# A change to a kernel

A Trainium2 kernel in raw Bass for eight cores. Each change is traced through the code before it is run; then its result is given, and at the end why.

## The inputs

From the reference program:

~~~python
kernel_name = 'mk_macaron_d2_jaxref_r8_dd94d2'
~~~

The reference program's inputs, by name, type and shape, before any split over the cores:

~~~text
L0_attn_x_bld: float32 [16, 512, 128]
L0_attn_Wq: float32 [128, 16, 64]
L0_attn_Wkv_down: float32 [128, 32]
L0_attn_Wk_up: float32 [32, 16, 64]
L0_attn_Wv_up: float32 [32, 16, 64]
L0_attn_Wout: float32 [16, 64, 128]
L0_ffn_gate_w: float32 [128, 8]
L0_ffn_gate_b: float32 [8]
L0_ffn_expert_w: float32 [8, 128, 128]
L0_ffn_expert_b: float32 [8, 128]
L1_attn_w_qkv: float32 [128, 3072]
L1_attn_w_out: float32 [1024, 128]
L1_attn_b_out: float32 [128]
L1_attn_w_th: float32 [16, 16]
L1_ffn_prototypes: float32 [32, 128]
L1_ffn_B: float32 [32, 16, 128]
L1_ffn_A: float32 [32, 128, 16]
L1_ffn_bias: float32 [32, 128]
L1_ffn_temp: float32 []
~~~

## The kernel

This version passes the check below. Parts that the changes do not touch are left out, as marked.

~~~python
import concourse.bass as bass
from concourse import mybir
from contextlib import ExitStack
F32 = mybir.dt.float32
BF16 = mybir.dt.bfloat16
F32R = mybir.dt.float32r
ALU = mybir.AluOpType
ACT = mybir.ActivationFunctionType
AX = mybir.AxisListType
P = 128
CORES = 8
NB, L, D = 16 // CORES, 512, 128
NT = L // P
H, HD = 16, 64
# ... lines 15 to 18 left out
LD = 32
NPROTO, RANK = 32, 16
NR = NPROTO * RANK
# ... lines 22 to 32 left out
def keep_warm(nc, m, bank, n):
    for _ in range(n):
        nc.tensor.matmul(bank[:, 0:P], m.ident[:, :], m.ident[:, :], start=True, stop=True)
class Signal:
    def __init__(self, nc, name, per=1):
        self.sem, self.per = nc.alloc_semaphore(name), per
    def at(self, use, k=None):
        return use * self.per + (self.per if k is None else k)
class Chain(Signal):
# ... lines 42 to 46 left out
class Side:
# ... lines 48 to 62 left out
class Norm:
# ... lines 64 to 80 left out
    def vector_sums(self, dve, u):
        nc = self.nc
        dve.wait_ge(self.bn_done.sem, self.bn_done.at(u))
        nc.vector.tensor_tensor(self.sums[:, 0, :], self.st[:, :, 1], self.st[:, :, 4], ALU.add)
        nc.vector.tensor_tensor(self.sums[:, 1, :], self.st[:, :, 1], self.st[:, :, 4], ALU.subtract)
        nc.vector.scalar_tensor_tensor(self.sums[:, 2, :], self.st[:, :, 2], EPS * D, self.st[:, :, 5],
                                       ALU.add, ALU.add).then_inc(self.sums_done.sem, 1)
# ... lines 88 to 93 left out
    def vector_var(self, dve, u):
        nc = self.nc
        dve.wait_ge(self.diff_done.sem, self.diff_done.at(u))
        nc.vector.scalar_tensor_tensor(self.var_eps[:, :], self.sums[:, 2, :], 1.0 / D, self.sums[:, 3, :],
                                       ALU.mult, ALU.add).then_inc(self.stats_done.sem, 1)
# ... lines 99 to 128 left out
class MoeHead:
    LOW_AT, HIGH_AT, LOW_OUT, HIGH_OUT, PAIR_AT, ADD_AT = (27, 41, 52, 56), (34, 40, 47, 54), (29, 46, 53, 57), (34, 40, 47, 56), (41, 43, 56, 57), (57, 57, 62, 62)
class Moe:
    TICKS = 65
    WARM = (1, 1, 5, 2)
    LOW_AT, HIGH_AT, LOW_OUT, HIGH_OUT, PAIR_AT, ADD_AT = (26, 44, 50, 59), (33, 41, 47, 55), (31, 46, 54, 61), (37, 44, 49, 55), (43, 51, 53, 59), (48, 53, 59, 64)
    def __init__(self, nc, sb, m):
# ... lines 136 to 141 left out
        self.wT = sb("moe_wT", [P, P])
# ... lines 143 to 149 left out
        self.wt_ps, self.wt_sb, self.bias_ps = s("weightsT"), s("weightsT_copied"), s("bias_product")
        self.y_low, self.y_high = s("low_experts", NT), s("high_experts", NT)
        self.parts, self.pairs, self.summed, self.done = s("parts", NT), s("pairs_summed", NT), s("parts_summed", NT), s("x_added", NT)
        self.gate = Chain(nc, "moe_gate_steps", 5)
        self.mix = Chain(nc, "moe_mix_steps", 4 * NT + 1)
    def on(self, use):
        return MoeHead if use == 0 else self
    def mixed(self, use, k):
        return self.mix.at(use, 4 * (k + 1) + (k > 0))
    def vector(self, dve):
        nc, m, norm = self.nc, self.m, self.norm
        lg, ex, small, w, gate, mix = self.lg, self.ex, self.small, self.w, self.gate, self.mix
        def add_low(use, b, k, e):
            if e == 0:
                dve.wait_ge(self.y_low.sem, self.y_low.at(use, k + 1))
            xk = m.x[:, b * NT + k, :]
            if mix.count:
                dve.wait_ge(mix.sem, mix.count)
            nc.vector.scalar_tensor_tensor(xk, m.side[0][:, e * D:(e + 1) * D], w[:, k, e:e + 1], xk,
                                           ALU.mult, ALU.add).then_inc(mix.sem, 1)
            mix.step()
        def tick(use, b, t):
            if t == 0:
# ... lines 173 to 175 left out
                else:
                    dve.wait_ge(self.done.sem, self.done.at(use - 1))
# ... lines 178 to 203 left out
            elif t == 25:
                dve.wait_ge(gate.sem, gate.step())
                nc.vector.tensor_reduce(small[:, 3, :], lg[:, :, :], AX.X, ALU.add).then_inc(gate.sem, 1)
# ... lines 207 to 214 left out
            for k in range(NT):
                if t == self.on(use).LOW_OUT[k]:
# ... lines 217 to 219 left out
                elif self.on(use).LOW_OUT[k] < t < self.on(use).LOW_OUT[k] + 4:
                    add_low(use, b, k, t - self.on(use).LOW_OUT[k])
            if t == 38:
# ... lines 223 to 225 left out
                nc.vector.tensor_tensor(xb, xb, m.side[0].rearrange("p (k o) -> p k o", o=D), ALU.add).then_inc(mix.sem, 1)
                mix.step()
        return tick
    def scalar(self, act):
# ... lines 230 to 241 left out
        def tick(use, b, t):
# ... lines 243 to 250 left out
            elif t == 31:
                act.wait_ge(self.wt_ps.sem, self.wt_ps.at(use))
                nc.scalar.copy(self.wT[:, :], m.side[1][:, 0:P]).then_inc(self.wt_sb.sem, 1)
            for k in range(NT):
                if t == self.on(use).HIGH_OUT[k]:
                    part_high(use, k, (4, 5))
                elif t == self.on(use).HIGH_OUT[k] + 1:
                    part_high(use, k, (6, 7))
        return tick
    def pool(self, pool):
        nc, m = self.nc, self.m
        def add_pairs(use, k):
            q = k % 2
            pool.wait_ge(self.parts.sem, self.parts.at(use, k + 1))
            nc.gpsimd.tensor_tensor(self.sum2[:, q], self.part[:, q, 0:2], self.part[:, q, 2:4], ALU.add).then_inc(self.pairs.sem, 1)
            pool.wait_ge(self.pairs.sem, self.pairs.at(use, k + 1))
            if k == 0 and use:
                pool.wait_ge(self.done.sem, self.done.at(use - 1))
            nc.gpsimd.tensor_tensor(self.total[:, k], self.sum2[:, q, 0], self.sum2[:, q, 1], ALU.add).then_inc(self.summed.sem, 1)
        def add_high(use, b, k):
            pool.wait_ge(self.mix.sem, self.mixed(use, k) + (k == 0))
            pool.wait_ge(self.summed.sem, self.summed.at(use, k + 1))
            xk = m.x[:, b * NT + k, :]
            nc.gpsimd.tensor_tensor(xk, xk, self.total[:, k], ALU.add).then_inc(self.done.sem, 1)
        def tick(use, b, t):
            if t == 5:
                self.norm.pool_rstd(pool, use)
            for k in range(NT):
                if t == self.on(use).PAIR_AT[k]:
                    add_pairs(use, k)
                if t == self.on(use).ADD_AT[k]:
                    add_high(use, b, k)
        return tick
    def tensor(self, pe):
        nc, m, norm = self.nc, self.m, self.norm
        def experts(k, half, signal):
            nc.tensor.matmul(m.side[half], self.xnT[:, k * P:(k + 1) * P], m.expert_w[:, half * L:(half + 1) * L],
                             start=True, stop=True).then_inc(signal.sem, 1)
        def tick(use, b, t):
            if t == 12:
                if use in m.side_free_for_moe:
                    pe.wait_ge(*m.side_free_for_moe[use])
                norm.tensor(pe, use, m.side[0])
            elif t == 16:
                pe.wait_ge(norm.out.sem, norm.out.at(use))
                if use == 0:
                    pe.wait_ge(*m.gate_loaded)
                nc.tensor.matmul(m.side[1][:, 0:NT * NE].rearrange("p (k e) -> p k e", e=NE), m.ident[:, :], bc(m.gate_b[:, :], 1, NT),
                                 start=True, stop=False, skip_group_check=True)
                for k in range(NT):
                    last = nc.tensor.matmul(m.side[1][:, k * NE:(k + 1) * NE], self.xnT[:, k * P:(k + 1) * P],
                                            m.gate_w[:, :], start=False, stop=(k == NT - 1), skip_group_check=True)
                last.then_inc(self.logits.sem, 1)
            elif t == 29:
                pe.wait_ge(self.w_done.sem, self.w_done.at(use))
                nc.tensor.transpose(m.side[1][:, 0:P], self.w[:, :, :].rearrange("p k e -> p (k e)"),
                                    m.ident[:, :]).then_inc(self.wt_ps.sem, 1)
            elif t == 36:
                pe.wait_ge(self.wt_sb.sem, self.wt_sb.at(use))
                pe.wait_ge(self.mix.sem, self.mixed(use, 0))
                if use == 0:
                    pe.wait_ge(m.expert_b_loaded, 16 * NT)
                nc.tensor.matmul(m.side[0], self.wT[:, :], m.expert_b[:, :, :].rearrange("p k o -> p (k o)"),
                                 start=True, stop=True).then_inc(self.bias_ps.sem, 1)
            for k in range(NT):
                if t == self.on(use).LOW_AT[k]:
                    if k:
                        pe.wait_ge(self.mix.sem, self.mixed(use, k - 1) + (k == 1))
                    else:
                        keep_warm(nc, m, m.side[0], self.WARM[use])
                        if use == 0:
                            pe.wait_ge(*m.first_loaded)
                    experts(k, 0, self.y_low)
                if t == self.on(use).HIGH_AT[k]:
                    if k:
                        pe.wait_ge(self.parts.sem, self.parts.at(use, k))
                    else:
# ... lines 328 to 333 stand in the diff
    WEIGH_AT, DOWN_AT, TURN_AT, BACK_AT, UP_AT = (42, 48, 52, 56), (36, 46, 48, 54), (47, 50, 55, 57), (45, 60, 62, 63), (56, 58, 61, 62)
    def __init__(self, nc, sb, m):
        self.nc, self.m = nc, m
        self.norm = Norm(nc, sb, m, "proto")
        t = lambda name: sb("proto_" + name, [P, NT, NPROTO])
        self.x2 = sb("proto_x2", [P, NT])
        self.d2, self.eq, self.rest, self.key = t("d2"), t("eq"), t("rest"), t("key")
        self.first, self.second, self.w = t("first"), t("second"), t("w")
        self.dist = sb("proto_dist", [P, 2, NT])
        self.small = sb("proto_small", [P, 10, NT])
        self.wT = sb("proto_wT", [P, P])
        self.hw = sb("proto_hw", [P, 2, NPROTO, RANK])
        self.hwT = sb("proto_hwT", [P, NR // P, L])
        self.squares_out = self.hwT[:, 0, :].rearrange("p (k d) -> p k d", d=D)
        self.xnT = sb("proto_xnT", [P, L])
        s = lambda name, per=1: Signal(nc, "proto_" + name, per)
        self.cross, self.sq, self.pair_done, self.dist_done = s("cross_products"), s("xn_squares"), s("two_smallest"), s("distances")
        self.gap, self.e_done, self.w_done = s("distance_gap"), s("second_exp"), s("weights")
# ... lines 352 to 363 stand in the diff
        nc, m, norm = self.nc, self.m, self.norm
        d2, eq, key, first, second, small, top = self.d2, self.eq, self.key, self.first, self.second, self.small, self.top
        def smallest(value, onehot, at, done, i):
            v, kmax = small[:, at, :], small[:, at + 1, :]
            dve.wait_ge(top.sem, top.step()) if i else None
            if i == 0:
                nc.vector.tensor_reduce(v, value, AX.X, ALU.min).then_inc(top.sem, 1)
            elif i == 1:
                nc.vector.tensor_tensor(eq[:, :, :], value, bc(v, 2, NPROTO), ALU.is_equal).then_inc(top.sem, 1)
            elif i == 2:
                nc.vector.tensor_tensor(key[:, :, :], eq[:, :, :], bc(m.rank_back[:, :], 1, NT), ALU.mult).then_inc(top.sem, 1)
            elif i == 3:
                nc.vector.tensor_reduce(kmax, key[:, :, :], AX.X, ALU.max).then_inc(top.sem, 1)
            else:
                nc.vector.tensor_tensor(onehot, key[:, :, :], bc(kmax, 2, NPROTO), ALU.is_equal).then_inc(done.sem, 1)
        def weigh(use, k):
            dve.wait_ge(self.h.sem, self.h.at(use, k + 1))
            if k >= 2:
                dve.wait_ge(self.ht.sem, self.ht.at(use, k - 1))
            nc.vector.tensor_tensor(self.hw[:, k % 2], self.down_bank(use, k).rearrange("p (n r) -> p n r", r=RANK),
                                    bc(self.w[:, k, :], 2, RANK), ALU.mult).then_inc(self.hw_done.sem, 1)
        def add(use, b):
            dve.wait_ge(self.o.sem, self.o.at(use))
            xb = m.x[:, b * NT:(b + 1) * NT, :]
            nc.vector.tensor_tensor(xb, xb, m.side[0].rearrange("p (k o) -> p k o", o=D), ALU.add).then_inc(self.done.sem, 1)
        def tick(use, b, t):
            if t == 0:
                if use and use != self.LAST:
                    dve.wait_ge(self.done.sem, self.done.at(use - 1))
                dve.wait_ge(*m.x_for_proto[use])
                norm.vector_partials(use, b, (NT - 1,) if use == self.LAST else (0, 1))
            elif t == 1:
                if use != self.LAST:
                    norm.vector_partials(use, b, (2, 3))
            elif t == 2:
                norm.vector_sums(dve, use)
            elif t == 3:
                norm.vector_mean(dve, use)
            elif t == 4:
                norm.vector_var(dve, use)
            elif t in (9, 10):
                norm.vector_apply(dve, use, b, ((0, 1), (2, 3))[t - 9])
                if t == 10 and use == self.LAST:
                    add(use - 1, b - 1)
            elif 20 <= t < 25:
                if t == 20:
                    dve.wait_ge(self.near.sem, self.near.at(use))
                    top.begin(use)
                smallest(d2[:, :, :], first[:, :, :], 0, top, t - 20)
            elif t == 25:
                dve.wait_ge(top.sem, top.step())
                nc.vector.scalar_tensor_tensor(self.rest[:, :, :], first[:, :, :], BIG, d2[:, :, :], ALU.mult, ALU.add).then_inc(top.sem, 1)
            elif 26 <= t < 31:
                if t == 26:
                    dve.wait_ge(top.sem, top.step())
                smallest(self.rest[:, :, :], second[:, :, :], 2, self.pair_done, t - 26)
            elif t == 34:
                dve.wait_ge(self.dist_done.sem, self.dist_done.at(use))
                nc.vector.tensor_tensor(small[:, 4, :], self.dist[:, 1, :], self.dist[:, 0, :], ALU.subtract).then_inc(self.gap.sem, 1)
            elif t == 37:
                dve.wait_ge(self.pair_done.sem, self.pair_done.at(use))
                dve.wait_ge(self.e_done.sem, self.e_done.at(use))
                nc.vector.tensor_scalar(small[:, 6, :], small[:, 5, :], 2.0, 2.0, ALU.mult, ALU.add).then_inc(top.sem, 1)
            elif t == 38:
                nc.vector.tensor_tensor(second[:, :, :], second[:, :, :], bc(small[:, 5, :], 2, NPROTO), ALU.mult).then_inc(top.sem, 1)
            elif t == 39:
                dve.wait_ge(top.sem, top.step())
                nc.vector.reciprocal(small[:, 7, :], small[:, 6, :]).then_inc(top.sem, 1)
            elif t == 40:
                dve.wait_ge(top.sem, top.step())
                nc.vector.tensor_tensor(first[:, :, :], first[:, :, :], second[:, :, :], ALU.add).then_inc(top.sem, 1)
                top.step()
# ... lines 436 to 447 stand in the diff
        def square(use, ks):
            for k in ks:
                last = nc.scalar.activation(self.squares_out[:, k, :], self.norm.xn[:, k, :], ACT.Square,
                                            accum_out=self.x2[:, k:k + 1])
            if k == NT - 1:
                last.then_inc(self.sq.sem, 1)
        def tick(use, b, t):
            if t in (11, 12) and use != self.LAST:
                act.wait_ge(self.norm.xn_done.sem, self.norm.xn_done.at(use))
                square(use, ((0, 1), (2, 3))[t - 11])
            elif t == 14:
                if use == self.LAST:
                    act.wait_ge(self.norm.xn_done.sem, self.norm.xn_done.at(use))
                    act.wait_ge(self.o.sem, self.o.at(use - 1))
                    square(use, (0,))
                self.norm.scalar(act, use, self.norm_bank(use), self.xnT[:, :])
                if use == self.LAST:
                    square(use, (1, 2, 3))
            elif t == 18:
                act.wait_ge(self.sq.sem, self.sq.at(use))
                act.wait_ge(self.cross.sem, self.cross.at(use))
                for k in range(NT):
                    last = nc.scalar.activation(self.d2[:, k, :], m.side[1][:, k * NPROTO:(k + 1) * NPROTO], ACT.Relu,
                                                bias=self.x2[:, k:k + 1], scale=-2.0)
                last.then_inc(self.near.sem, 1)
            elif t == 35:
                act.wait_ge(self.gap.sem, self.gap.at(use))
                nc.scalar.activation(self.small[:, 5, :], self.small[:, 4, :], ACT.Exp, scale=m.neg_inv_t[:, 0:1]).then_inc(self.e_done.sem, 1)
# ... lines 476 to 483 stand in the diff
        return tick
    def pool(self, pool):
        nc, m = self.nc, self.m
        def tick(use, b, t):
            if t == 5:
                self.norm.pool_rstd(pool, use)
            elif t == 22:
                pool.wait_ge(self.top.sem, self.top.at(use, 1))
                nc.gpsimd.tensor_tensor(self.dist[:, 0, :], self.small[:, 0, :], m.half[:, 0, :], ALU.pow)
            elif t == 29:
                pool.wait_ge(self.top.sem, self.top.at(use, 7))
                nc.gpsimd.tensor_tensor(self.dist[:, 1, :], self.small[:, 2, :], m.half[:, 1, :], ALU.pow).then_inc(self.dist_done.sem, 1)
        return tick
    def tensor(self, pe):
        nc, m, norm = self.nc, self.m, self.norm
        def down(use, k):
            if k and use != self.LAST:
                pe.wait_ge(self.hw_done.sem, self.hw_done.at(use, k))
            nc.tensor.matmul(self.down_bank(use, k), self.xnT[:, k * P:(k + 1) * P], m.BT[:, :, :].rearrange("p c r -> p (c r)"),
                             start=True, stop=True).then_inc(self.h.sem, 1)
        def turn(use, k):
            pe.wait_ge(self.hw_done.sem, self.hw_done.at(use, k + 1))
# ... lines 506 to 517 stand in the diff
                last = nc.tensor.matmul(m.side[0][:, k * D:(k + 1) * D], self.hwT[:, q, k * P:(k + 1) * P], m.AT[:, q, :],
                                        start=False, stop=(k == NT - 1 and q == NR // P - 1), skip_group_check=True)
            if k == NT - 1:
                last.then_inc(self.o.sem, 1)
        def tick(use, b, t):
            if t == 12:
                norm.tensor(pe, use, self.norm_bank(use))
            elif t == 16:
                pe.wait_ge(norm.out.sem, norm.out.at(use))
                nc.tensor.matmul(m.side[1][:, 0:P].rearrange("p (k n) -> p k n", n=NPROTO), m.ident[:, :], bc(m.proto_sq[:, :], 1, NT),
                                 start=True, stop=False, skip_group_check=True)
                for k in range(NT):
                    last = nc.tensor.matmul(m.side[1][:, k * NPROTO:(k + 1) * NPROTO], self.xnT[:, k * P:(k + 1) * P],
# ... lines 531 to 555 stand in the diff
    WARM_FIRST, WARM = 9, (5, 3, 4, 0, 0, 6, 8, 0, 3, 0, 2)
    ACT_AT = (18, 27, 28, 28, 31, 36, 36, 49, 57, 58, 65)
    def __init__(self, nc, m, a, latent, weights):
        self.nc, self.m, self.a, self.weights = nc, m, a, weights
        sem = lambda name: nc.alloc_semaphore("prep_" + name)
        self.cleared, self.filled, self.ident_ready = sem("cleared"), sem("filled"), sem("ident_ready")
        self.causal_ready, self.rows_cleared = sem("masks_causal"), sem("masks_cleared")
        self.window_steps, self.masks_ready = sem("window_steps"), sem("masks_ready")
        self.made, self.copied = sem("made"), sem("copied")
        self.first_loaded, self.latent_loaded, self.proto_loaded = sem("first_weights_loaded"), sem("latent_weights_loaded"), sem("proto_weights_loaded")
        p = latent.p[:, :, :, :].rearrange("p u j k -> p (u j k)")
        pT = latent.pT[:, :, :, :].rearrange("p u k q -> p (u k q)")
        at = 0
        def carve(flat, rows, n):
            nonlocal at
            at += n
            return flat[0:rows, at - n:at]
        self.wq0 = carve(p, P, NC * P).rearrange("p (c n) -> p c n", c=NC)
        self.wku = carve(p, LD, NC * P).rearrange("p (c n) -> p c n", c=NC)
        self.wvu = carve(p, LD, NC * P).rearrange("p (c n) -> p c n", c=NC)
        self.wo0 = carve(p, P, NC * D).rearrange("p (c n) -> p c n", c=NC)
        self.T0q = carve(p, P, NC * P).rearrange("p (c n) -> p c n", c=NC)
        self.T0k = carve(p, P, NC * LD).rearrange("p (c n) -> p c n", c=NC)
        self.T0v = carve(p, P, NC * LD).rearrange("p (c n) -> p c n", c=NC)
        self.Bn = carve(p, P, NR).rearrange("p (c n) -> p c n", n=P)
        at = 0
        self.An = carve(pT, P, NR)
        self.protos = carve(pT, NPROTO, P)
        self.causal = carve(pT, P, P)
        self.window = carve(pT, P, 2 * HG * KW).rearrange("p (a h k) -> p a h k", a=2, h=HG)
        self.back = carve(pT, P, NPROTO).bitcast(mybir.dt.int32)
        self.gate_loaded = nc.alloc_semaphore("prep_gate_weights_loaded")
        self.gate_loads = [
            (m.gate_w[:, :], a["gate_w"]),
            (m.gate_b[:, :], a["gate_b"].partition_broadcast(P)),
        ]
        self.first_loads = [
            (m.expert_w[:, :].rearrange("d (e o) -> d e o", o=D), a["expert_w"].rearrange("e d o -> d e o")),
        ]
        self.latent_loads = [
            (self.wq0.rearrange("p c n -> p (c n)"), a["Wq0"].rearrange("d h k -> d (h k)")),
            (self.wku.rearrange("p c n -> p (c n)"), a["Wk_up"].rearrange("d h k -> d (h k)")),
            (self.wvu.rearrange("p c n -> p (c n)"), a["Wv_up"].rearrange("d h k -> d (h k)")),
            (self.wo0, a["Wout0"].rearrange("h k o -> (h k) o").rearrange("(c p) o -> p c o", p=P)),
            (m.Wdown[:, :].rearrange("d (r c) -> d r c", c=LD), bc(a["Wkv_down"], 1, HG)),
        ]
        self.proto_loads = [
            (self.protos, a["prototypes"]),
            (self.Bn, a["Bf"].rearrange("n r i -> (n r) i").rearrange("(c p) i -> p c i", p=P)),
            (self.An.rearrange("o (n r) -> o n r", r=RANK), a["Af"].rearrange("n o r -> o n r")),
# ... lines 606 to 611 left out
        self.proto_transposes = [(m.protoT[:, :], [self.protos], self.all_proto),
                                 (m.BT[:, :, :], [self.Bn[:, c, :] for c in range(NR // P)], self.all_proto),
                                 (m.AT[:, :, :], [self.An[:, c * P:(c + 1) * P] for c in range(NR // P)], self.all_proto)]
# ... lines 615 to 618 left out
    def bank(self, n):
        return self.m.main[n % len(self.m.main)]
    def sync(self, sp):
        m, a = self.m, self.a
        x_view = lambda b: a["x_in"][b].rearrange("(k p) d -> p k d", p=P)
        sp.dma_start(m.x[:, 0:NT, :], x_view(0)).then_inc(m.x_loaded[0], 16)
        for dst, src in self.gate_loads:
            sp.dma_start(dst, src).then_inc(self.gate_loaded, 16)
        for dst, src in self.first_loads:
            sp.dma_start(dst, src).then_inc(self.first_loaded, 16)
        for dst, src in self.latent_loads:
            sp.dma_start(dst, src).then_inc(self.latent_loaded, 16)
        sp.wait_ge(self.cleared, 2)
        for k in range(NT):
            sp.dma_start(m.expert_b[32 * k:32 * k + NE, k, :], a["expert_b"]).then_inc(m.expert_b_loaded, 16)
        for b in range(1, NB):
            sp.dma_start(m.x[:, b * NT:(b + 1) * NT, :], x_view(b)).then_inc(m.x_loaded[b], 16)
        for dst, src in self.proto_loads:
            sp.dma_start(dst, src).then_inc(self.proto_loaded, 16)
        for dst, src in self.weights.loads(a):
            sp.dma_start(dst, src).then_inc(self.weights.loaded.sem, 16)
        for k in range(NT):
            sp.dma_start(m.proto_b[32 * k:32 * k + NPROTO, k, :], a["bias1"]).then_inc(m.proto_b_loaded, 16)
    def pool(self, pool, side):
# ... lines 643 to 646 left out
        nc.gpsimd.memset(m.proto_b[:, :, :], 0.0).then_inc(self.cleared, 1)
# ... lines 648 to 681 left out
    def scalar(self, act, side):
        nc, m = self.nc, self.m
        def copy_transposes(n, group):
            dst, srcs, _ = group
            act.wait_ge(self.made, n + 1)
            rows = sum(x.shape[0] for x in srcs)
            src = self.bank(n)[:, 0:rows]
# ... lines 689 to 695 left out
        def copy_outputs(n, s):
            act.wait_ge(self.made, n + 1)
            for j in (s, s + 2):
                rows = slice(j * LD, (j + 1) * LD)
                last = nc.scalar.copy(m.Wvo0[rows, :, :], self.bank(n)[rows, :].rearrange("p (g o) -> p g o", o=D))
# ... lines 701 to 714 left out
    def tensor(self, pe, side):
        nc, m = self.nc, self.m
        def free(n):
            if n >= len(m.main):
                pe.wait_ge(self.copied, n - len(m.main) + 1)
            return self.bank(n)
        def transpose(n, group):
            _, srcs, loaded = group
            bank, rows = free(n), srcs[0].shape[0]
            keep_warm(nc, m, bank, self.WARM[n])
            pe.wait_ge(*loaded)
            for j, src in enumerate(srcs):
                last = nc.tensor.transpose(bank[:, j * rows:(j + 1) * rows], src, m.ident[0:rows, 0:rows])
            last.then_inc(self.made, 1)
        def queries(n, s):
            k, bank = slice(s * HD, (s + 1) * HD), free(n)
            keep_warm(nc, m, bank, self.WARM[n])
# ... lines 732 to 735 left out
        def outputs(n, s):
            k, bank = slice(s * HD, (s + 1) * HD), free(n)
            keep_warm(nc, m, bank, self.WARM[n])
# ... lines 739 to 745 left out
        keep_warm(nc, m, self.bank(0), self.WARM_FIRST)
# ... lines 747 to 760 left out
class Weights:
# ... lines 762 to 782 left out
    def needs(self, n):
        kind, w, q = self.GROUPS[n]
        if kind == "VO":
            return 1 + self.GROUPS.index(("T", 0, q))
        return 1 + self.GROUPS.index(("T", 0, 4)) if kind == "first" else 0
# ... lines 788 to 840 left out
class Fold:
# ... lines 842 to 853 left out
    def vector(self, dve):
        nc, m = self.nc, self.m
        def tick(use, b, t):
            x, y = m.temp[:, 0:1], m.temp[:, 1:2]
            if t == 0:
                dve.wait_ge(*m.weights_loaded)
                dve.wait_ge(*m.prepared)
                nc.vector.tensor_reduce(m.row_mask[:, :], m.ident[:, :].rearrange("p (g l) -> p l g", l=DL),
                                        AX.X, ALU.add).then_inc(self.mask_done.sem, 1)
# ... lines 863 to 880 left out
    def tensor(self, pe):
        nc, m = self.nc, self.m
        def mix(n):
# ... lines 884 to 888 left out
            nc.tensor.matmul(m.side[(n + 1) % 2], m.kron[:, :, :].rearrange("p h l -> p (h l)"),
                             m.rows[:, n * L:(n + 1) * L], start=True, stop=True).then_inc(self.products.sem, 1)
        def tick(use, b, t):
# ... lines 892 to 895 left out
            elif t in self.MIX_AT:
                mix(self.MIX_AT.index(t))
        return tick
    def scalar(self, act):
        nc, m = self.nc, self.m
        def tick(use, b, t):
# ... lines 902 to 904 left out
            elif t == self.IN_AT:
                act.wait_ge(self.rows_out.sem, 16)
                act.dma_start(m.rows[:, :], self.per_g.rearrange("g (l e) o -> (g l) (e o)", l=DL)).then_inc(self.rows_in.sem, 16)
# ... lines 908 to 910 left out
            elif t - 1 in self.MIX_AT:
                n = self.MIX_AT.index(t - 1)
# ... lines 913 to 923 left out
class Latent:
    NU = NT * NG
    UNITS = NB * NU
# ... lines 927 to 935 left out
    WARM = (3, 7)
# ... lines 937 to 970 left out
    def allocate(self, sb):
        self.norm = Norm(self.nc, sb, self.m, "latent")
        self.xnT = sb("latent_xnT", [P, NB, L])
# ... lines 974 to 976 left out
        self.latS = sb("latent_stack", [P, NB, L], F32R)
        self.lat = sb("lat", [P, NB, NT, LD])
# ... lines 979 to 984 left out
        self.psS, self.psJ = self.m.main[0:self.SBANKS], self.m.main[self.SBANKS:6]
# ... lines 986 to 988 left out
        before = sum(1 + (v % NT >= 2) for v in range(u))
# ... lines 990 to 1012 left out
    def made(self, n):
        return self.FIRST.index(n) + 1 if n in self.FIRST else n + 1
# ... lines 1015 to 1027 left out
    def bank(self, job):
        return self.psJ[self.jobs.index(job) % len(self.psJ)]
# ... lines 1030 to 1033 left out
    def freed(self, job):
        kind, b, n = job
        if kind == "turn":
            dve = self.by_dve(job)
            return self.back[dve].sem, self.copies(dve, self.turn_jobs.index(job) + 1)
# ... lines 1039 to 1045 left out
    def vector(self, dve, side):
# ... lines 1047 to 1071 left out
        def copy_back(jobs):
            for job in jobs:
                if self.by_dve(job):
                    _, u, k = job
                    dve.wait_ge(self.turned.sem, self.turn_jobs.index(job) + 1)
                    nc.vector.tensor_copy(self.pT[:, u % 2, k, :], self.bank(job)).then_inc(self.back[True].sem, 1)
        def add(outs):
            for job in outs:
# ... lines 1080 to 1082 left out
                nc.vector.tensor_tensor(xq, xq, self.bank(job)[:, 0:D], ALU.add).then_inc(self.added.sem, 1)
        dve.wait_ge(m.moe.done.sem, m.moe.done.at(0))
# ... lines 1085 to 1094 left out
        for s in range(self.STEPS):
            m.side_steps(side, s)
            for slot in range(self.SLOTS):
# ... lines 1098 to 1100 left out
                if slot == self.DVE_ADD:
                    add(self.outs(s - 5))
# ... lines 1103 to 1111 left out
                if (s, slot) == self.NORM_STATS:
                    dve.wait_ge(m.moe.done.sem, m.moe.done.at(1))
# ... lines 1114 to 1118 left out
    def scalar(self, act, side):
# ... lines 1120 to 1138 left out
        def copy_back(jobs):
            for job in jobs:
                if not self.by_dve(job):
                    _, u, k = job
                    act.wait_ge(self.turned.sem, self.turn_jobs.index(job) + 1)
# ... lines 1144 to 1200 left out
    def sync(self, sp):
        for group in range(1, NB * NG):
            b, g = divmod(group, NG)
            i = group % 2
            if group >= 2:
                sp.wait_ge(self.scores.sem, self.packs_through((group - 1) * NT - 1, HG))
            sp.wait_ge(self.high.sem, self.high.at(b, self.raised(g + 2)))
            for r in range(self.COPIES):
                if r == 2:
                    sp.wait_ge(self.low.sem, self.low.at(b, self.made(g + 2)))
                for j in range(HG):
                    sp.dma_start(self.qS[r * LD:(r + 1) * LD, i, j, :].bitcast(F32),
                                 (self.qh if r < 2 else self.ql)[j * LD:(j + 1) * LD, i, :].bitcast(F32)).then_inc(self.stacked.sem, 16)
    def tensor(self, pe, side):
# ... lines 1215 to 1222 left out
        def turn_norm(b):
            bank = take(("norm", b, 0))
            keep_warm(nc, m, bank, self.WARM[b])
# ... lines 1226 to 1238 left out
        def score(u, beat):
# ... lines 1240 to 1250 left out
            for j in range(j0, j1):
                nc.tensor.matmul(bank[:, j - j0, :], self.qS[:, (b * NG + g) % 2, j, qb * P:(qb + 1) * P], self.latS[:, b, 0:(qb + 1) * P],
                                 start=True, stop=False, skip_group_check=True)
                last = nc.tensor.matmul(bank[:, j - j0, qb * P:(qb + 1) * P], m.identb[:, :], m.causal[:, :], start=False, stop=True,
                                        skip_group_check=True)
# ... lines 1256 to 1314 left out
class Local:
    WB = P // QW
    KEYS = 2 * QW
    UNITS = NB * NW
# ... lines 1319 to 1326 left out
    WARM = (0, 0)
# ... lines 1328 to 1361 left out
    def allocate(self, sb):
        self.norm = Norm(self.nc, sb, self.m, "local")
        self.xnT = sb("local_xnT", [P, NB, QW + L])
        self.kwin = sb("kwin", [P, NB, NW, self.KEYS])
        self.xwin = sb("xwin", [P, NB, self.NPAIR, D])
        self.qk = sb("local_qk", [P, NB, NC, 2, QW + L])
# ... lines 1368 to 1370 left out
        self.x_first = sb("local_x_first", [P, NB, P])
        self.x_const = sb("local_x_const", [P, NB, 1 + P])
# ... lines 1373 to 1376 left out
        self.psS, self.psJ = self.m.main[0:2], self.m.main[2:6]
# ... lines 1378 to 1400 left out
    def bank(self, job):
        return self.psJ[self.jobs.index(job) % len(self.psJ)]
# ... lines 1403 to 1420 left out
        bank = self.bank(("proj", b, n))
# ... lines 1422 to 1446 left out
    def pool(self, pool, side):
# ... lines 1448 to 1454 left out
        def add_bias(b):
            pool.wait_ge(self.norm.xn_done.sem, self.norm.xn_done.at(b))
            xb = m.x[:, b * NT:(b + 1) * NT, :]
            nc.gpsimd.tensor_tensor(xb, xb, bc(m.b_out[:, :], 1, NT), ALU.add).then_inc(self.biased.sem, 1)
# ... lines 1459 to 1475 left out
    def vector(self, dve, side):
# ... lines 1477 to 1502 left out
        def add(outs):
            for job in outs:
# ... lines 1505 to 1508 left out
                xk = m.x[:, b * NT + k, :]
                nc.vector.tensor_tensor(xk, xk, self.bank(job)[:, 0:D], ALU.add).then_inc(self.added.sem, 1)
                if b == NB - 1 and k:
                    dve.wait_ge(self.added.sem, self.added.at(b, k))
                    m.proto.norm.vector_partials(m.proto.LAST, b, (k - 1,))
        def sum_M(half):
            at = slice(half * D // 2, (half + 1) * D // 2)
            nc.vector.tensor_reduce(self.M_sum[:, at], m.M1[:, :, at].rearrange("p h o -> p o h"), AX.X, ALU.add).then_inc(self.summed.sem, 1)
        dve.wait_ge(m.proto.done.sem, m.proto.done.at(0))
# ... lines 1518 to 1532 left out
        for s in range(self.STEPS):
            self.side_steps(side, s)
            for slot in range(self.SLOTS):
# ... lines 1536 to 1546 left out
                if slot == self.DVE_ADD:
                    add(self.outs(s - 2))
                if (s, slot) == self.NORM_STATS:
                    dve.wait_ge(m.proto.done.sem, m.proto.done.at(1))
# ... lines 1551 to 1618 left out
    def tensor(self, pe, side):
# ... lines 1620 to 1627 left out
        def turn_norm(b):
            bank = take(("norm", b, 0))
            keep_warm(nc, m, bank, self.WARM[b])
# ... lines 1631 to 1651 left out
        def score(v):
# ... lines 1653 to 1659 left out
            for i in range(2):
                if v:
                    pe.wait_ge(self.exp.sem, self.exp.at(2 * (v - 1) + i))
                nc.tensor.matmul(self.psS[i][:, 0:NG * KW], m.identb[:, :], m.window[:, min(w + i, 1), i:i + NG * KW],
                                 start=True, stop=False, skip_group_check=True)
            for g in range(NG):
                for i in range(2):
                    at = w + i
                    for j in range(HG):
                        c, s = divmod(g * HG + (j ^ i), 2)
                        rows = slice(s * HD, (s + 1) * HD)
                        last = nc.tensor.matmul(self.psS[i][j * QW:(j + 1) * QW, g * KW + 1 - i:(g + 1) * KW - i],
                                                self.qk[rows, b, c, 0, (at + 1) * QW:(at + 2) * QW], self.qk[rows, b, c, 1, at * QW:at * QW + self.KEYS],
                                                start=False, stop=(g == NG - 1), skip_group_check=True)
# ... lines 1674 to 1743 left out
def program(nc, x_in, Wq0, Wkv_down, Wk_up, Wv_up, Wout0, gate_w, gate_b, expert_w, expert_b,
            w_qkv, w_out, b_out, w_th, prototypes, Bf, Af, bias1, temp, out):
    inputs = locals()
    stored = nc.alloc_semaphore("stored")
    ctx = ExitStack()
    with ctx:
        class m:
            pass
        def allocator(stack):
            return lambda name, shape, dt=F32: stack.enter_context(nc.sbuf_tensor(name, shape, dt))
        sb = allocator(ctx)
        m.x = sb("x_res", [P, NB * NT, D])
# ... lines 1756 to 1765 left out
        m.proto_b = sb("proto_b", [P, NT, D])
        m.temp = sb("temp", [P, 2])
        m.neg_inv_t = sb("neg_inv_t", [P, 1])
        m.BT = sb("BT", [P, NR // P, P])
        m.AT = sb("AT", [P, NR // P, D])
# ... lines 1771 to 1777 left out
        m.main, m.side = banks[0:6], banks[6:8]
        m.x_loaded = [nc.alloc_semaphore(f"x{b}_loaded") for b in range(NB)]
        m.expert_b_loaded, m.proto_b_loaded = nc.alloc_semaphore("expert_biases_loaded"), nc.alloc_semaphore("proto_biases_loaded")
        m.moe, m.proto = moe, proto = Moe(nc, sb, m), Proto(nc, sb, m)
        latent, local = Latent(nc, m), Local(nc, m)
        m.x_for_moe = [(m.x_loaded[0], 16), (m.x_loaded[1], 16), (latent.added.sem, latent.added.at(0)), (latent.added.sem, latent.added.at(1))]
        m.x_for_proto = [(moe.done.sem, moe.done.at(2)), (moe.done.sem, moe.done.at(3)),
# ... lines 1785 to 1787 left out
        with ExitStack() as stack:
# ... lines 1789 to 1800 left out
            m.rows = lsb("rows_per_h", [P, H * D])
# ... lines 1802 to 1804 left out
            m.side_free_for_weights = (moe.done.sem, moe.done.at(1))
# ... lines 1806 to 1811 left out
            beside_latent1 = ticks("moe", moe, 2, 0) + ticks("proto", proto, 0, 0)
            beside_local0 = ticks("moe", moe, 3, 1) + ticks("proto", proto, 1, 1)
            m.after_local = [ticks("proto", proto, 2 + b, b) for b in range(NB)]
            def side_steps(side, s):
                if s == latent.FIRST_STEPS:
                    side.finish()
                    side.start(beside_latent01, latent.SIDE[1])
                if s == latent.SWITCH:
                    side.finish()
                    side.start(beside_latent1, latent.SIDE[2])
            m.side_steps = side_steps
            def side_of(engine, eng):
                programs = {"vector": lambda x: x.vector(eng), "scalar": lambda x: x.scalar(eng),
                            "pool": lambda x: x.pool(eng), "tensor": lambda x: x.tensor(eng)}[engine]
                return Side({"moe": programs(moe), "proto": programs(proto), "weights": programs(weights), "fold": programs(fold)})
            def start_latent(side):
                side.start(beside_latent0, latent.SIDE[0])
            with nc.Block() as block:
                @block.sync
                def _(sp):
                    prepare.sync(sp)
                    latent.sync(sp)
                @block.gpsimd
                def _(pool):
                    side = side_of("pool", pool)
                    side.start(m.first_side, len(m.first_side))
                    prepare.pool(pool, side)
                    start_latent(side)
                    latent.pool(pool, side)
                @block.vector
                def _(dve):
                    side = side_of("vector", dve)
                    side.start(m.first_side, len(m.first_side))
                    prepare.vector(dve, side)
                    start_latent(side)
                    latent.vector(dve, side)
                @block.scalar
                def _(act):
                    side = side_of("scalar", act)
                    side.start(m.first_side, len(m.first_side))
                    prepare.scalar(act, side)
                    start_latent(side)
                    latent.scalar(act, side)
                @block.tensor
                def _(pe):
                    side = side_of("tensor", pe)
                    side.start(m.first_side, len(m.first_side))
                    prepare.tensor(pe, side)
                    start_latent(side)
                    latent.tensor(pe, side)
        nc.all_engine_barrier()
        with ExitStack() as stack:
            local.allocate(allocator(stack))
# ... lines 1865 to 1874 stand in the diff
                    side.start(beside_local0, local.SIDE[0])
                    local.pool(pool, side)
                @block.vector
                def _(dve):
                    side = side_of("vector", dve)
                    side.start(beside_local0, local.SIDE[0])
                    local.vector(dve, side)
                @block.scalar
                def _(act):
                    side = side_of("scalar", act)
                    side.start(beside_local0, local.SIDE[0])
                    local.scalar(act, side)
                @block.tensor
                def _(pe):
                    side = side_of("tensor", pe)
                    side.start(beside_local0, local.SIDE[0])
                    local.tensor(pe, side)
_INS = ['L0_attn_x_bld', 'L0_attn_Wq', 'L0_attn_Wkv_down', 'L0_attn_Wk_up', 'L0_attn_Wv_up', 'L0_attn_Wout',
        'L0_ffn_gate_w', 'L0_ffn_gate_b', 'L0_ffn_expert_w', 'L0_ffn_expert_b', 'L1_attn_w_qkv', 'L1_attn_w_out',
        'L1_attn_b_out', 'L1_attn_w_th', 'L1_ffn_prototypes', 'L1_ffn_B', 'L1_ffn_A', 'L1_ffn_bias', 'L1_ffn_temp']
def kernel(**inputs):
    import numpy as _np
    from concourse.bass_utils import run_bass_kernel_spmd as _run
    nc = bass.Bass("TRN2", target_bir_lowering=False)
    shared, args = {}, []
    for name in _INS:
        a = _np.ascontiguousarray(inputs[name])
        if name == 'L1_ffn_temp':
            a = a.reshape(1)
        shape = a.shape
        if name == 'L0_attn_x_bld':
            x = a
            shape = (NB,) + a.shape[1:]
        else:
            shared[f"in_{name}"] = a
        args.append(nc.dram_tensor(f"in_{name}", shape, mybir.dt.from_np(a.dtype), kind="ExternalInput").ap())
    out = nc.dram_tensor("out", (NB, L, D), F32, kind="ExternalOutput").ap()
    program(nc, *args, out)
    maps = [dict(shared, in_L0_attn_x_bld=_np.ascontiguousarray(x[c * NB:(c + 1) * NB])) for c in range(CORES)]
    r = _run(nc, maps, core_ids=list(range(CORES)))
    return _np.concatenate([r.results[c]["out"] for c in range(CORES)], axis=0)
~~~

## The check

Each version is built for the chip and then run in the instruction-level simulator with its race detector on. The run must end, and the outputs must be finite and agree with the reference within bounds. A version can fail by a data race, a semaphore race, a deadlock, NaN or inf, wrong values, a read of memory that it has not written, or a refusal by the build. The simulator fills memory that was never written with NaN and refuses most reads of bytes that still belong to an earlier tile. The race detector takes semaphore waits and drains, with what follows from them, as order. Queue order serves between TensorE's matmuls and transposes, except in the row-tile case below; on another engine it does not order a compute instruction's write after an earlier compute instruction's read, whatever the distance. It also counts as data races, when nothing orders them, two engines on one PSUM bank and 32-partition quadrant, reads included; two matmuls from different row tiles of one tiling mode into one bank and quadrant; and two Pool instructions in which different Q7 cores both read or both write the same 16 partitions, the cores being counted from each operand's start partition. A wait on an engine's compute instruction covers its earlier compute instructions. Most reads of SBUF or PSUM bytes last written under another tensor's name are refused, padding included.

## Change 1, to the kernel above

~~~diff
--- before.py
+++ after.py
@@ -328,6 +328,9 @@
                         pe.wait_ge(self.wt_sb.sem, self.wt_sb.at(use))
                     experts(k, 1, self.y_high)
         return tick
+class ProtoLast:
+    WEIGH_AT, DOWN_AT, TURN_AT, BACK_AT, UP_AT = (44, 45, 46, 47), (36, 36, 36, 36), (45, 46, 48, 50), (45, 46, 47, 48), (47, 49, 51, 52)
+    WARM = 14
 class Proto:
     TICKS = 64
     LAST = 2 * NB - 1
@@ -352,12 +355,17 @@
         self.wt_ps, self.wt_sb = s("weightsT"), s("weightsT_copied")
         self.h, self.hw_done, self.ht, self.ht_sb = s("down", NT), s("down_weighted", NT), s("downT", NT), s("downT_copied", NT)
         self.o, self.done = s("up"), s("x_added")
+        self.last_o, self.last_done = s("last_up", NT), s("last_x_added", NT)
         self.near = s("distances_squared")
         self.top = Chain(nc, "proto_nearest_steps", 14)
     def down_bank(self, use, k):
         return self.m.main[k] if use == self.LAST else self.m.side[0]
+    def on(self, use):
+        return ProtoLast if use == self.LAST else self
     def norm_bank(self, use):
         return self.m.main[0] if use == self.LAST else self.m.side[0]
+    def last_up_bank(self, k):
+        return self.m.main[k][:, 0:D]
     def turn_bank(self, use, k):
         return self.m.main[NT + k % 2] if use == self.LAST else self.m.side[1]
     def vector(self, dve):
@@ -436,12 +444,17 @@
             elif t == 41:
                 dve.wait_ge(top.sem, top.step())
                 nc.vector.tensor_tensor(self.w[:, :, :], first[:, :, :], bc(small[:, 7, :], 2, NPROTO), ALU.mult).then_inc(self.w_done.sem, 1)
-            elif t in self.WEIGH_AT:
-                if t == self.WEIGH_AT[0]:
+            elif t in self.on(use).WEIGH_AT:
+                if t == self.on(use).WEIGH_AT[0]:
                     dve.wait_ge(self.w_done.sem, self.w_done.at(use))
-                weigh(use, self.WEIGH_AT.index(t))
-            elif t == 63 and use != self.LAST - 1:
+                weigh(use, self.on(use).WEIGH_AT.index(t))
+            elif t == 63 and use < self.LAST - 1:
                 add(use, b)
+            elif t == 63 and use == self.LAST:
+                for k in range(NT):
+                    dve.wait_ge(self.last_o.sem, k + 1)
+                    xk = m.x[:, b * NT + k, :]
+                    nc.vector.tensor_tensor(xk, xk, self.last_up_bank(k), ALU.add).then_inc(self.last_done.sem, 1)
         return tick
     def scalar(self, act):
         nc, m = self.nc, self.m
@@ -476,8 +489,8 @@
             elif t == 44:
                 act.wait_ge(self.wt_ps.sem, self.wt_ps.at(use))
                 nc.scalar.copy(self.wT[:, :], m.side[1][:, 0:P]).then_inc(self.wt_sb.sem, 1)
-            elif t in self.BACK_AT:
-                k = self.BACK_AT.index(t)
+            elif t in self.on(use).BACK_AT:
+                k = self.on(use).BACK_AT.index(t)
                 act.wait_ge(self.ht.sem, self.ht.at(use, k + 1))
                 nc.scalar.copy(self.hwT[:, :, k * P:(k + 1) * P],
                                self.turn_bank(use, k).rearrange("p (c t) -> p c t", t=P)).then_inc(self.ht_sb.sem, 1)
@@ -506,12 +519,22 @@
             free = k - 1 if use == self.LAST else k
             if free > 0:
                 pe.wait_ge(self.ht_sb.sem, self.ht_sb.at(use, free))
-            elif k == 0:
+            elif k == 0 and use != self.LAST:
                 pe.wait_ge(self.wt_sb.sem, self.wt_sb.at(use))
             flat = self.hw[:, k % 2].rearrange("p n r -> p (n r)")
             for q in range(NR // P):
                 last = nc.tensor.transpose(self.turn_bank(use, k)[:, q * P:(q + 1) * P], flat[:, q * P:(q + 1) * P], m.ident[:, :])
             last.then_inc(self.ht.sem, 1)
+        def last_up(k):
+            if k == 0:
+                pe.wait_ge(self.wt_sb.sem, self.wt_sb.at(self.LAST))
+            pe.wait_ge(self.hw_done.sem, self.hw_done.at(self.LAST, k + 1))
+            nc.tensor.matmul(self.last_up_bank(k), self.wT[:, :], m.proto_b[:, k, :], start=True, stop=False, skip_group_check=True)
+            pe.wait_ge(self.ht_sb.sem, self.ht_sb.at(self.LAST, k + 1))
+            for q in range(NR // P):
+                last = nc.tensor.matmul(self.last_up_bank(k), self.hwT[:, q, k * P:(k + 1) * P], m.AT[:, q, :],
+                                        start=False, stop=(q == NR // P - 1), skip_group_check=True)
+            last.then_inc(self.last_o.sem, 1)
         def up(use, k):
             pe.wait_ge(self.ht_sb.sem, self.ht_sb.at(use, k + 1))
             for q in range(NR // P):
@@ -531,25 +554,26 @@
                                             m.protoT[:, :], start=False, stop=(k == NT - 1), skip_group_check=True)
                 last.then_inc(self.cross.sem, 1)
             elif t == 43:
+                if use == self.LAST:
+                    pe.wait_ge(self.done.sem, self.done.at(use - 1))
+                    keep_warm(nc, m, m.side[0], ProtoLast.WARM)
                 pe.wait_ge(self.w_done.sem, self.w_done.at(use))
                 nc.tensor.transpose(m.side[1][:, 0:P], self.w[:, :, :].rearrange("p k n -> p (k n)"),
                                     m.ident[:, :]).then_inc(self.wt_ps.sem, 1)
             for k in range(NT):
-                if t == self.TURN_AT[k]:
+                if t == self.on(use).TURN_AT[k]:
                     turn(use, k)
-                if t == (self.DOWN_AT[0] if use == self.LAST else self.DOWN_AT[k]):
+                if t == (self.on(use).DOWN_AT[0] if use == self.LAST else self.on(use).DOWN_AT[k]):
                     down(use, k)
-            if t == self.UP_AT[0]:
+            if t == self.on(use).UP_AT[0] and use != self.LAST:
                 pe.wait_ge(self.hw_done.sem, self.hw_done.at(use))
-                if use == self.LAST:
-                    pe.wait_ge(self.done.sem, self.done.at(use - 1))
                 if use == 0:
                     pe.wait_ge(m.proto_b_loaded, 16 * NT)
                 nc.tensor.matmul(m.side[0], self.wT[:, :], m.proto_b[:, :, :].rearrange("p k o -> p (k o)"),
                                  start=True, stop=False, skip_group_check=True)
             for k in range(NT):
-                if t == self.UP_AT[k]:
-                    up(use, k)
+                if t == self.on(use).UP_AT[k]:
+                    last_up(k) if use == self.LAST else up(use, k)
         return tick
 class Prepare:
     PE_AT = (17, 19, 21, 21, 30, 32, 33, 39, 42, 53, 61)
@@ -1865,10 +1889,13 @@
             with nc.Block() as block:
                 @block.sync
                 def _(sp):
-                    for b in range(NB):
-                        sp.wait_ge(proto.done.sem, proto.done.at(2 + b))
-                        sp.dma_start(out[b].rearrange("(k p) d -> p k d", p=P), m.x[:, b * NT:(b + 1) * NT, :]).then_inc(stored, 16)
-                    sp.wait_ge(stored, 16 * NB)
+                    rows = [out[b].rearrange("(k p) d -> p k d", p=P) for b in range(NB)]
+                    sp.wait_ge(proto.done.sem, proto.done.at(2))
+                    sp.dma_start(rows[0], m.x[:, 0:NT, :]).then_inc(stored, 16)
+                    for k in (0, 2):
+                        sp.wait_ge(proto.last_done.sem, k + 2)
+                        sp.dma_start(rows[1][:, k:k + 2, :], m.x[:, NT + k:NT + k + 2, :]).then_inc(stored, 16)
+                    sp.wait_ge(stored, 16 * 3)
                 @block.gpsimd
                 def _(pool):
                     side = side_of("pool", pool)
~~~

### Trace

1. The diff, hunk by hunk.
 - New `ProtoLast`: tick tables and `WARM = 14`.
 - New signals `last_o` and `last_done`; new helpers `on` and `last_up_bank(k)`, which is `main[k]`, columns 0 to 127.
 - Vector tick: `WEIGH_AT` comes from the selected table. At tick 63 `add` runs only for `use < LAST - 1`, while LAST runs four adds from `main[k]`.
 - Scalar tick: `BACK_AT` is selected.
 - `turn(0)` drops the `wt_sb` wait for LAST.
 - New `last_up`.
 - PE tick: the `done` wait moves to tick 43, with 14 warm matmuls into `side[0]`. TURN, DOWN and UP are selected, and the wide bias matmul is skipped for LAST.
 - Sync: one store for batch 0 and two half stores for batch 1, with a total of `16 * 3`.

2. Which uses are touched? NB = 2, so LAST = 3. Uses 0, 1 and 2 get `self` from `on`, so their tables are unchanged. Vector tick 63 previously ran `add` for uses 0, 1 and 3. Now it runs for 0 and 1, and use 2 is still added by LAST tick 10 through `add(use - 1, b - 1)`. `done` therefore reaches 3 in total. Printed waits on it are `at(0)` = 1, `at(1)` = 2, `at(2)` = 3 and DVE tick 0's `at(use - 1)` for uses 1 and 2. The old sync wait for `at(3)` = 4 is gone. No printed line waits for 4.

3. Do any new ticks collide in an `elif` chain? DVE has 44 to 47 against fixed ticks up to 41 and 63. ACT has 45 to 48 against 44 and 35. On PE, the TURN, DOWN and UP tests are independent ifs. For LAST, DOWN is 36 for every k, exactly as before. All ticks are below 64. None is shadowed.

4. PE order for LAST: four downs at 36; warm and wT transpose at 43; turn0 at 45, turn1 at 46, up0 at 47, turn2 at 48, up1 at 49, turn3 at 50, up2 at 51, up3 at 52. `h`, `hw_done`, `ht` and `ht_sb`, with per = 4, have base 12.
 - turn0 waits `hw_done` 13. DVE weigh0 needs `h` 13 and `w_done`, both available.
 - turn1 waits `hw_done` 14. Weigh1 has no `ht` wait.
 - up0 waits `wt_sb` 4, `hw_done` 13 and `ht_sb` 13. ACT copies wT at 44 after `wt_ps`, then back0 after `ht` 13.
 - turn2 waits `ht_sb` 13 and `hw_done` 15. Weigh2 waits `ht` 13, from turn0.
 - up1 waits `ht_sb` 14, which follows turn1.
 - turn3 waits `ht_sb` 14 and `hw_done` 16. Weigh3 waits `ht` 14.
 - up2 and up3 wait `ht_sb` 15 and 16, after turn2 and turn3.
Each wait points to something issued without needing a later PE step. There is no cycle.

5. Could PE tick 43 hang on `done.at(2)`? DVE issues that increment at LAST tick 10, after `o.at(2)`, which comes from use 2's up3 on PE at tick 62. PE issued that before LAST's ticks. ACT at LAST tick 14 also already needs `o.at(2)`. The wait is satisfied, and DVE does it ahead of `w_done`.

6. Are the warm matmuls safe in `side[0]`? Its last printed reader is DVE's use-2 add, closed by `pe.wait_ge(self.done.sem, self.done.at(use - 1))`. LAST's norm and downs use `main`, and its turns use `main[4]` and `main[5]`. Nothing in LAST reads `side[0]` afterwards. The operands are `m.ident`, long written.

7. Does `last_up(k)` overwrite a down product still being read? Both use bank `main[k]`. DVE weigh k reads it and increments `hw_done` to 12 + k + 1, and `last_up` waits `hw_done.at(self.LAST, k + 1)` before `start=True`. For k = 3 that is 16, the final weigh. The final DVE add of `main[k]` waits `last_o` at k + 1, whose increment sits on that bank's last accumulating matmul. While DVE reads bank 0, PE may write bank 1, a different bank. No collision.

8. Accumulation: in each bank `start=True` clears the bits of its quadrants and writes columns 0 to 127. With NR = 512 there are four q matmuls with `start=False`, which add there, and no other group opens in that bank. The Trainium skill's PSUM page describes this clear-then-add rule. Stale columns 128 to 511 are never read.

9. Does the split bias product give the same value? `wT` row 32k + n holds weight n of token block k. `m.proto_b[:, k, :]` has `bias1` in rows 32k to 32k + 31 and zeros elsewhere from the memset. The [128,128] by [128,128] product leaves block k's bias, identical to columns k*D of the old wide product. `proto_b_loaded` was awaited by PE at use 0, so the load is ordered.

10. The removed `wt_sb` wait in turn0: does turn0 need ACT order from it? It writes `main[4]`, which Local used. `hw_done` 13 follows DVE's `w_done`, which follows `e_done` from ACT tick 35, so ACT reads issued before that are covered. Between ticks 35 and 44 ACT has only the wT copy, from `side[1]`. DVE reads are covered by `hw_done` itself. `wT` is read only in `last_up`, where the wait reappears at k = 0.

11. `hwT` and `hw`: ACT back k writes `hwT` after `ht` 12 + k + 1. The use-2 up reads of `hwT` precede that on PE, and a wait on an engine's compute instruction covers its earlier compute instructions. ACT's square outputs into `hwT[:, 0]` ended with `sq`, which ACT itself awaited at tick 18. Weigh0 and weigh1 overwrite `hw` after `h` 13, behind use 2's turn2 and turn3. Weigh2 and weigh3 are covered by `ht`.

12. Final adds: `xk` is `m.x[:, 4 + k, :]`, with one SBUF and one PSUM input, legal on VectorE. Earlier DVE writes of x reach this point through `hw_done`, PE and `last_o`. Earlier Pool writes are upstream of the norm. The batch 0 store reads blocks 0 to 3, disjoint from them.

13. Stores: batch 0 waits `done` 3, after add(2). The halves wait `last_done` 2 and 4 and read blocks 4 and 5, then 6 and 7, each written by the counted adds, which come from one engine in order. Three DMAs give 48, and the sole wait on `stored` is for 48, so no intermediate count is used.

14. The interleaving of after-local ticks stands in omitted lines, as does the total of semaphores, which grows by two. The printed lines give no sign of either breaking. The riskiest new access is `last_up` restarting `main[k]` under DVE's weigh, closed by its `hw_done` wait. The forecast is that the check is met.

Verdict before the run: it passes the check (chance of passing: 88 in 100).

### Result

The version passed the check. It also gave the right result on a Trainium2 chip.

## Why change 1 passed

A near version failed with a data race:

~~~text
PsumBankConflict: PSUM bank conflict (core 0): DVE READ(bank6) and the earlier PE WRITE(bank6) both use PSUM bank 6, partitions 0-31, and nothing orders them: the earlier instruction is PE instruction #2269 and engine DVE is only synchronized with PE instructions through #2255.
Prior Instruction I-6025 :  PE Matmult out=[dt.float32@bank6_set+256:[[512, 128], [1, 128]]] in=[dt.float32@proto_b_set+256:[[512, 128], [1, 128]], dt.float32@proto_wT_set:[[128, 128], [1, 128]]] start_tensor_calc=True stop_tensor_calc=False tile_size=(128, 128) tile_position=(0, 0) 
[cut]
~~~

From that version to this one:

~~~diff
--- before.py
+++ after.py
@@ -366,5 +366,5 @@
         return self.m.main[0] if use == self.LAST else self.m.side[0]
     def last_up_bank(self, k):
-        return (self.m.side[0] if k % 2 == 0 else self.m.main[k])[:, k * D:(k + 1) * D]
+        return self.m.main[k][:, 0:D]
     def turn_bank(self, use, k):
         return self.m.main[NT + k % 2] if use == self.LAST else self.m.side[1]
@@ -529,5 +529,5 @@
             if k == 0:
                 pe.wait_ge(self.wt_sb.sem, self.wt_sb.at(self.LAST))
-                pe.wait_ge(self.hw_done.sem, self.hw_done.at(self.LAST, NT))
+            pe.wait_ge(self.hw_done.sem, self.hw_done.at(self.LAST, k + 1))
             nc.tensor.matmul(self.last_up_bank(k), self.wT[:, :], m.proto_b[:, k, :], start=True, stop=False, skip_group_check=True)
             pe.wait_ge(self.ht_sb.sem, self.ht_sb.at(self.LAST, k + 1))
~~~

The riskiest place is the per-block output bank. `last_up` restarts `main[k]`, which still holds the down product that DVE's `weigh` reads, and DVE later reads it in the tick 63 add.

Two lines keep this right. `pe.wait_ge(self.hw_done.sem, self.hw_done.at(self.LAST, k + 1))` puts each restart after that block's weigh, at counts 13 to 16. `return self.m.main[k][:, 0:D]` gives each block its own bank, so `dve.wait_ge(self.last_o.sem, k + 1)` covers every PE write to the bank being read.

The near version placed even blocks in `m.side[0]`, which is bank 6. Block 0 took columns 0 to 127 and block 2 took columns 256 to 383. The message names a PE write at `bank6_set+256` with operand `proto_b_set+256`, which is block 2's bias product. The DVE instruction is cut. The numbers identify it as block 0's add, released by `last_o` at 1. In the tick order of step 4, the PE instructions after block 0's last matmul are four transposes, five matmuls and four transposes. Block 2's bias product is then the fourteenth, and 2255 + 14 = 2269.

Disjoint columns do not help. The stated check and the Trainium skill's PSUM page both forbid two engines on one bank and quadrant at once. The near version's `NT` wait ordered only the weighs, not the later add. The finer wait alone, with the old banks, was not run.

The trace in hindsight. The forecast was right. Step 7 decided it: it tied each restart of `main[k]` to its weigh and noted that DVE's read of bank 0 meets PE writes only in other banks. The pass settles, for the checker, step 14's doubt about the omitted after-local interleaving and the semaphore total. Step 10's point that Local used `main[4]` rests on the printed `self.m.main[2:6]`, but Local's last reads of that bank are in lines left out. Step 5's statement that PE issued use 2's last `up` before LAST's ticks rests on the same omitted interleaving as step 14. The separate chip run gave the right result.

To carry over. When a reader starts on one block's result before later blocks are computed, check that no later block's matmul writes the same PSUM bank and quadrant unless it is ordered after that read. A per-block completion count orders only the matmuls up to that block, and disjoint columns do not separate the engines.
